# A change to a kernel

A Trainium2 kernel in Tile for eight cores. Each change is traced through the code before it is run; then its result is given, and at the end why.

## The reference

~~~python
import numpy as np
import jax
import jax.numpy as jnp
def _softmax(x, axis=-1):
    return jax.nn.softmax(x, axis=axis)
def _gelu(x):
    return jax.nn.gelu(x, approximate=True)
def _silu(x):
    return jax.nn.silu(x)
def _sigmoid(x):
    return jax.nn.sigmoid(x)
def _layernorm(x, axis=-1, eps=1e-5):
    m = jnp.mean(x, axis=axis, keepdims=True)
    v = jnp.var(x, axis=axis, keepdims=True)
    return (x - m) / jnp.sqrt(v + eps)
def _scatter_add(tgt, idx, src, axis=0):
    return tgt.at[idx].add(src)
def _segment_sum(src, seg, n):
    return jax.ops.segment_sum(src, seg, n)
kernel_name = 'mk_conv_seq_d1_conv_nchw512_a78a9c'
def setup_float32(seed: int = 0):
    np.random.seed(seed)
    _w = jnp.asarray
    def _rec_inputs():
        import jax
        import jax.numpy as jnp
        _gk = jax.random.key(0)
        x = -0.000125 + 0.9999 * jax.random.normal(jax.random.fold_in(_gk, 1), (4, 512, 128, 128), jnp.float32)
        return x
    x = _rec_inputs()
    def _L0_conv_setup():
        import jax, jax.numpy as jnp
        import numpy as np
        B, C, H, W = (4, 512, 128, 128)
        CQ = C // 8
        key = jax.random.key(0)
        ks = jax.random.split(key, 8)
        s = 0.05
        return {'x': jax.random.normal(ks[0], (B, C, H, W), jnp.float32), 'Wq': jax.random.normal(ks[1], (CQ, C), jnp.float32) * s, 'bq': jax.random.normal(ks[2], (CQ,), jnp.float32) * s, 'Wk': jax.random.normal(ks[3], (CQ, C), jnp.float32) * s, 'bk': jax.random.normal(ks[4], (CQ,), jnp.float32) * s, 'Wv': jax.random.normal(ks[5], (C, C), jnp.float32) * s, 'bv': jax.random.normal(ks[6], (C,), jnp.float32) * s, 'gamma': jax.random.uniform(ks[7], (1,), jnp.float32)}
    _L0_conv_all = _L0_conv_setup()
    _L0_conv_in = {k: v for k, v in _L0_conv_all.items() if k in ('Wq', 'bq', 'Wk', 'bk', 'Wv', 'bv', 'gamma', )}
    del _L0_conv_all
    return {
        "x": x,
        "L0_conv_Wq": _L0_conv_in["Wq"],
        "L0_conv_bq": _L0_conv_in["bq"],
        "L0_conv_Wk": _L0_conv_in["Wk"],
        "L0_conv_bk": _L0_conv_in["bk"],
        "L0_conv_Wv": _L0_conv_in["Wv"],
        "L0_conv_bv": _L0_conv_in["bv"],
        "L0_conv_gamma": _L0_conv_in["gamma"],
    }
def reference_float32(x, L0_conv_Wq, L0_conv_bq, L0_conv_Wk, L0_conv_bk, L0_conv_Wv, L0_conv_bv, L0_conv_gamma):
    import jax
    import jax.numpy as jnp
    def _L0_conv_ref(x, Wq, bq, Wk, bk, Wv, bv, gamma):
        import jax, jax.numpy as jnp
        import numpy as np
        B, C, H, W = (4, 512, 128, 128)
        CQ = C // 8
        q = jnp.einsum('oc,bchw->bohw', Wq, x) + bq[None, :, None, None]
        k = jnp.einsum('oc,bchw->bohw', Wk, x) + bk[None, :, None, None]
        v = jnp.einsum('oc,bchw->bohw', Wv, x) + bv[None, :, None, None]
        h = x.shape[2]
        energy_H = jnp.einsum('bchw,bciw->bhwi', q, k)
        diag = jnp.eye(h, dtype=bool)[:, None, :]
        energy_H = jnp.where(diag, -jnp.inf, energy_H)
        energy_W = jnp.einsum('bchw,bchj->bhwj', q, k)
        attn = jax.nn.softmax(jnp.concatenate([energy_H, energy_W], axis=-1), axis=-1)
        attn_H, attn_W = (attn[..., :h], attn[..., h:])
        out = jnp.einsum('bciw,bhwi->bchw', v, attn_H)
        out = out + jnp.einsum('bchj,bhwj->bchw', v, attn_W)
        return gamma[0] * out + x
    def _gn(v, G=32, eps=1e-5):
        B_, C_, H_, W_ = v.shape
        g = v.reshape(B_, G, C_ // G, H_, W_)
        m = jnp.mean(g, axis=(2, 3, 4), keepdims=True)
        s = jnp.var(g, axis=(2, 3, 4), keepdims=True)
        return ((g - m) / jnp.sqrt(s + eps)).reshape(v.shape)
    def _ln_c(v, eps=1e-6):
        m = jnp.mean(v, axis=1, keepdims=True)
        s = jnp.var(v, axis=1, keepdims=True)
        return (v - m) / jnp.sqrt(s + eps)
    def _ln_t(v, eps=1e-5):
        m = jnp.mean(v, axis=-1, keepdims=True)
        s = jnp.var(v, axis=-1, keepdims=True)
        return (v - m) / jnp.sqrt(s + eps)
    def _to_tokens(v):
        B_, C_, H_, W_ = v.shape
        return v.reshape(B_, C_, H_ * W_).transpose(0, 2, 1)
    def _from_tokens(t, like):
        B_, C_, H_, W_ = like.shape
        return t.transpose(0, 2, 1).reshape(B_, C_, H_, W_)
    x = _L0_conv_ref(x, L0_conv_Wq, L0_conv_bq, L0_conv_Wk, L0_conv_bk, L0_conv_Wv, L0_conv_bv, L0_conv_gamma)
    return x
_drawn_inputs = setup_float32
def setup_float32(seed=0):
    import zlib
    import numpy as np
    out = dict(_drawn_inputs(seed))
    spreads = {}
    factors = {}
    for name, (base, spread) in spreads.items():
        noise = np.random.default_rng([zlib.crc32(name.encode()), seed]).standard_normal(out[name].shape)
        drawn = base * np.exp(spread * noise) if base else spread * noise
        out[name] = jnp.asarray(drawn.astype(out[name].dtype))
    for name, factor in factors.items():
        out[name] = (out[name] * factor).astype(out[name].dtype)
    return out
def setup_inputs():
    return {k: jnp.asarray(v).astype(jnp.bfloat16) for k, v in setup_float32(0).items()}
def reference(**inputs):
    out = reference_float32(**{k: v.astype(jnp.float32) for k, v in inputs.items()})
    return jax.tree.map(lambda v: v.astype(jnp.bfloat16), out)
~~~

## The kernel

This version passes the check below.

~~~python
from concourse import bass, mybir
from concourse.libnrt import logical_to_physical_core_id, get_dma_mask_from_physical, PhysicalAddress
from concourse.masks import make_identity
BF = mybir.dt.bfloat16
F32 = mybir.dt.float32
ACTF = mybir.ActivationFunctionType
ALU = mybir.AluOpType
AX = mybir.AxisListType
GROUPS = [list(range(8))]
P = 128
def input_shard_spec():
    return {"x": (None, None, ("core_a", "core_b", "hbm"), None)}
def kernel(tc, ins, outs):
    nc = tc.nc
    x, out = ins["x"], outs[0]
    pid = nc.sync.partition_id()
    def gather(land, z, stream):
        with tc.collective(replica_groups=GROUPS, shared_outs=[land], sems=1,
                           stream=stream, alternate_barrier_sems=True) as cc:
            for arm in tc.SwitchCoreId([mybir.EngineType.Pool], n=256):
                r = arm.logical % 8
                me = arm.pa.phys
                def phys(s):
                    return logical_to_physical_core_id(arm.logical - r + s, arm.node_id_4) % 128
                if r == 0:
                    cc.wait_entry_barrier(synchronizes=[])
                    n = sum(get_dma_mask_from_physical(phys(s), me).bit_count() for s in range(1, 8))
                    cc.wait_inc(cc.sems[0], n, acquire=[land])
                else:
                    pa = PhysicalAddress.from_phys(phys(0))
                    cc.remote_dma(land[:, r - 1], z, remote_sem=cc.sems[0], pid=pa.pnc, routing_id=pa.rid,
                                  dma_engine_mask=get_dma_mask_from_physical(me, phys(0)))
    def alltoall(*moves):
        k = len(moves)
        dsts, srcs = [m[0] for m in moves], [m[1] for m in moves]
        swap = [len(d.shape) == 3 and d.shape[1] == 16 for d in dsts]
        pushed = nc.gpsimd.remote_dma_broadcast_local_sem_inc
        made = {}
        with tc.collective(replica_groups=GROUPS, shared_outs=dsts, shared_ins=srcs, sems=2 * k + 2, stream="x",
                           alternate_barrier_sems=True) as cc:
            landed, fetched, done, sent = cc.sems[:k], cc.sems[k:2 * k], cc.sems[2 * k], cc.sems[2 * k + 1]
            def transfers(m, to, mask, pnc, rid):
                key = (m, to, mask, pnc, rid)
                if key in made:
                    return made[key]
                d, s, _ = moves[m]
                engines = [e for e in range(16) if mask >> e & 1]
                def piece(a, b):
                    dst = bass.Dst(b) if rid is None else bass.Dst(b, rid=rid, pnc=pnc, write_sem=landed[m].sem)
                    return [bass.Src(a, pnc=pnc, read_sem=done.sem)], [dst]
                if swap[m]:
                    calls = []
                    for half in range(2):
                        lists = [[] for _ in engines]
                        for i in range(16):
                            p = 16 * to + i
                            lists[i % len(engines)] += [piece(s[p:p + 1, j], d[j:j + 1, i]) for j in range(8 * half, 8 * half + 8)]
                        calls.append([bass.RemoteDMATransfer(dma_engine_mask=1 << e, pieces=l) for e, l in zip(engines, lists)])
                else:
                    calls = [[bass.RemoteDMATransfer(dma_engine_mask=mask, pieces=[
                        piece(s[:, t, 256 * to:256 * to + 256], d[:, t, 0:256]) for t in range(2)])]]
                made[key] = calls
                return calls
            def n_fetch(mask):
                return [mask.bit_count() * (2 if w else 1) for w in swap]
            for arm in tc.SwitchCoreId([mybir.EngineType.Pool], n=256):
                r = arm.logical % 8
                me = arm.pa.phys
                def phys(s):
                    return logical_to_physical_core_id(arm.logical - r + s, arm.node_id_4) % 128
                if r == 0:
                    cc.wait_entry_barrier(synchronizes=[])
                    own = n_fetch(get_dma_mask_from_physical(phys(1), me))
                    reads = sum(own) + sum(sum(n_fetch(get_dma_mask_from_physical(phys(s), me))) for s in range(1, 8))
                    for m, d in enumerate(dsts):
                        cc.wait_inc(landed[m], 14 + own[m], acquire=[d])
                    cc.wait_inc(done, reads, acquire=[], acquire_for_writing=srcs)
                else:
                    pa = PhysicalAddress.from_phys(phys(0))
                    mask = get_dma_mask_from_physical(me, phys(0))
                    for m, (d, s, pat) in enumerate(moves):
                        cc.remote_dma_broadcast_einops(d, s, remote_sem=landed[m], rearrange=pat, local_sem=sent)
                    for m in range(k):
                        for call in transfers(m, r, mask, pa.pnc, None):
                            cc.remote_dma_fused(call, local_sem=fetched[m])
                        if r == 1:
                            for call in transfers(m, 0, mask, pa.pnc, pa.rid):
                                cc.remote_dma_fused(call, local_sem=sent)
                    n = n_fetch(mask)
                    for m, d in enumerate(dsts):
                        cc.wait_inc(landed[m], 14, acquire=[d])
                        cc.wait_inc(fetched[m], n[m], acquire=[d])
                    cc.wait_inc(sent, k * pushed + (sum(n) if r == 1 else 0), acquire=[], acquire_for_writing=srcs)
    with (
        tc.sbuf_pool(name="const", bufs=1) as cp,
        tc.sbuf_pool(name="xp", bufs=3) as xp,
        tc.sbuf_pool(name="vp", bufs=3) as vp,
        tc.sbuf_pool(name="dbl", bufs=2) as dp,
        tc.sbuf_pool(name="single", bufs=1) as sp,
        tc.sbuf_pool(name="small", bufs=2) as mp,
        tc.sbuf_pool(name="work", bufs=2) as wp,
        tc.sbuf_pool(name="land", bufs=2) as lp,
        tc.psum_pool(name="big", bufs=4) as pb,
        tc.psum_pool(name="pe", bufs=2) as pe,
        tc.psum_pool(name="pt", bufs=2) as pt,
    ):
        xt, vt, vot, oht, pr, pctt = {}, {}, {}, {}, {}, {}
        qkt = sp.tile([P, 2, 8, 16, 16], BF, name="qkt")
        qks, qkc = qkt[0:64], qkt[64:128]
        ident = cp.tile([P, P], BF, name="ident")
        negid = cp.tile([P, P], BF, name="negid")
        wqkT = cp.tile([P, 4, P], BF, name="wqkT")
        wvT = cp.tile([P, 4, 512], BF, name="wvT")
        bqk = cp.tile([P, 1], F32, name="bqk")
        gam = cp.tile([P, 1], F32, name="gam")
        gbv = cp.tile([P, 4], F32, name="gbv")
        bqkb = cp.tile([P, 1], BF, name="bqkb")
        gamb = cp.tile([P, 1], BF, name="gamb")
        bvb = cp.tile([P, 4], BF, name="bvb")
        def load_x(b):
            t = xp.tile([P, 2, 4, 1024], BF, name="xs")
            for G in range(2):
                for k in range(0, 4, 2):
                    nc.sync.dma_start(out=t[:, G, k:k + 2], in_=x[b, k * P:(k + 2) * P, 8 * G:8 * G + 8].rearrange("(k p) h w -> p k (h w)", p=P))
            xt[b] = t
        sa = vp.tile([P, 16, 256], BF, name="vrow")
        sb = vp.tile([P, 16, 256], BF, name="vrow")
        wqk = sb[:, 0:2].rearrange("p a c -> p (a c)")
        wv = sa[:].rearrange("p (m a) c -> p m (a c)", m=4)[:, :, 0:512]
        nc.scalar.dma_start(out=wqk[0:64], in_=ins["L0_conv_Wq"][:, :])
        nc.scalar.dma_start(out=wqk[64:128], in_=ins["L0_conv_Wk"][:, :])
        load_x(0)
        nc.scalar.dma_start(out=wv, in_=ins["L0_conv_Wv"].rearrange("(m p) c -> p m c", p=P))
        with nc.allow_non_contiguous_dma(reason="small"):
            nc.scalar.dma_start(out=bqkb[0:64], in_=ins["L0_conv_bq"].rearrange("(p o) -> p o", o=1))
            nc.scalar.dma_start(out=bqkb[64:128], in_=ins["L0_conv_bk"].rearrange("(p o) -> p o", o=1))
            nc.scalar.dma_start(out=bvb[:], in_=ins["L0_conv_bv"].rearrange("(m p) -> p m", p=P))
            nc.scalar.dma_start(out=gamb[:], in_=ins["L0_conv_gamma"].rearrange("(p o) -> p o", o=1).broadcast_to([P, 1]))
        make_identity(nc, ident[:])
        nc.vector.tensor_scalar_mul(negid[:], ident[:], -1e30)
        nc.vector.tensor_copy(bqk[:], bqkb[:])
        nc.vector.tensor_copy(gam[:], gamb[:])
        nc.vector.tensor_scalar(gbv[:], bvb[:], gam[:], None, op0=ALU.mult)
        tq = pt.tile([P, 4, P], BF, name="tps")
        for k in range(4):
            nc.tensor.transpose(tq[:, k], wqk[:, k * P:(k + 1) * P], ident[:])
        nc.vector.tensor_copy(wqkT[:], tq[:])
        for k in range(4):
            tv = pt.tile([P, 4, P], BF, name="tps")
            for m in range(4):
                nc.tensor.transpose(tv[:, m], wv[:, m, k * P:(k + 1) * P], ident[:])
            nc.vector.tensor_copy(wvT[:, k].rearrange("p (m c) -> p m c", m=4), tv[:])
        def qk_proj(b):
            xs = xt[b]
            qrow = sp.tile([64, 2048], BF, name="qrow")
            for g in range(4):
                ps = pb.tile([P, 512], F32, name="big")
                for k in range(4):
                    nc.tensor.matmul(ps[:], wqkT[:, k], xs[:, g // 2, k, (g % 2) * 512:(g % 2) * 512 + 512], start=(k == 0), stop=(k == 3))
                nc.scalar.activation(qrow[:, g * 512:(g + 1) * 512], ps[0:64], ACTF.Identity, bias=bqk[0:64])
                for t in range(2):
                    nc.vector.tensor_scalar(
                        qks[:, t, :, :, g * 4:(g + 1) * 4].rearrange("p s w h -> p h s w"),
                        ps[64 * t:64 * t + 64].rearrange("p (h s w) -> p h s w", h=4, s=8),
                        bqk[64 * t:64 * t + 64], None, op0=ALU.add)
            pr[b] = [qrow]
        def v_proj(u):
            b, f = u // 2, u % 2
            xs = xt[b]
            vt[u] = vp.tile([P, 16, 256], BF, name="vrow")
            for h2 in range(8):
                ps = pb.tile([P, 2, 256], F32, name="big")
                for i in range(2):
                    h = 2 * h2 + i
                    for k in range(4):
                        nc.tensor.matmul(ps[:, i], xs[:, h // 8, k, (h % 8) * P:(h % 8 + 1) * P], wvT[:, k, 256 * f:256 * f + 256],
                                         start=(k == 0), stop=(k == 3))
                nc.scalar.activation(vt[u][:, 2 * h2:2 * h2 + 2], ps[:], ACTF.Copy, scale=gam[:])
        def mv_qk():
            return (qkc.rearrange("p t r w h -> p t (r w h)"), qks.rearrange("p t r w h -> p t (r w h)"),
                    "R p t (S e) -> S p t (R e)")
        def mv_v(u):
            vot[u] = dp.tile([P, 16, 256], BF, name="vo")
            return (vot[u][:], vt[u][:], "R (S w) h c -> S (R h) w c")
        def mv_o(u):
            oht[u] = dp.tile([P, 16, 256], BF, name="ohr")
            return (oht[u][:], vot[u][:], "R (S h) w c -> S (R w) h c")
        def mv_st(b):
            sr = mp.tile([P, 16, 4], BF, name="sr")
            pr[b].append(sr)
            return (sr[:], pr[b][2][:], "R (S h) w c -> S (R w) h c")
        def col_weights(b):
            pct = sp.tile([P, 16, P], BF, name="pct")
            sc = mp.tile([P, 16, 4], BF, name="sc")
            lh = mp.tile([P, 16], F32, name="lh")
            nc.vector.memset(sc[:, :, 3:4], 0.0)
            for g in range(4):
                qcg = wp.tile([P, 4, 8, 16], BF, name="qcg")[64:128]
                nc.vector.tensor_copy(qcg, qkc[:, 0, :, 4 * g:4 * g + 4, :].rearrange("p r w h -> p w r h"))
                e = pe.tile([P, 4, P], F32, name="e")
                nc.tensor.matmul(e[:], negid[:], ident[:].unsqueeze(1).broadcast_to([P, 4, P]), start=True, stop=False)
                for i in range(4):
                    w = 4 * g + i
                    nc.tensor.matmul(e[:, i], qcg[:, i].rearrange("p r h -> p (r h)"), qkc[:, 1, :, w, :], start=False, stop=(i == 3))
                nc.vector.tensor_reduce(sc[:, 4 * g:4 * g + 4, 0], e[:], axis=AX.X, op=ALU.max, negate=True)
                pc = wp.tile([P, 4, P], BF, name="pc")
                for i in range(4):
                    w = 4 * g + i
                    nc.scalar.activation(pc[:, i], e[:, i], ACTF.Exp, bias=sc[:, w, 0:1], accum_out=lh[:, w:w + 1])
                tp = pt.tile([P, 4, P], BF, name="tps")
                for i in range(4):
                    nc.tensor.transpose(tp[:, i], pc[:, i], ident[:])
                nc.scalar.copy(pct[:, 4 * g:4 * g + 4], tp[:])
            nc.vector.tensor_copy(sc[:, :, 1], lh[:])
            nc.vector.tensor_tensor(sc[:, :, 2], lh[:], sc[:, :, 1], op=ALU.subtract)
            pr[b] += [pct, sc]
        def row_weights(b):
            qrow = pr[b][0]
            prow = sp.tile([P, 16, P], BF, name="prow")
            nmw = mp.tile([P, 16], F32, name="nmw")
            lw = mp.tile([P, 16], F32, name="lw")
            for g in range(4):
                e = pe.tile([P, 4, P], F32, name="e")
                for i in range(4):
                    h = 4 * g + i
                    kr = qks[:, 1, :, :, h].rearrange("p s w -> p (s w)")
                    nc.tensor.matmul(e[:, i], qrow[:, h * P:(h + 1) * P], kr, start=True, stop=True)
                nc.vector.tensor_reduce(nmw[:, 4 * g:4 * g + 4], e[:], axis=AX.X, op=ALU.max, negate=True)
                for i in range(4):
                    h = 4 * g + i
                    nc.scalar.activation(prow[:, h], e[:, i], ACTF.Exp, bias=nmw[:, h:h + 1], accum_out=lw[:, h:h + 1])
            pr[b] += [prow, nmw, lw]
        def column(u):
            pct, vo = pctt.get(u // 2) or pr[u // 2][1], vot[u]
            for w2 in range(8):
                ps = pb.tile([P, 2, 256], F32, name="big")
                for i in range(2):
                    w = 2 * w2 + i
                    nc.tensor.matmul(ps[:, i], pct[:, w], vo[:, w], start=True, stop=True)
                if w2 % 4 != 3:
                    nc.scalar.copy(vo[:, 2 * w2:2 * w2 + 2], ps[:])
                else:
                    nc.vector.tensor_copy(vo[:, 2 * w2:2 * w2 + 2], ps[:])
        def combine(b):
            _, _, _, sr, prow, nmw, lw = pr[b]
            lhr = mp.tile([P, 16], F32, name="lhr")
            nm = mp.tile([P, 16], F32, name="nm")
            ab = mp.tile([P, 2, 16], F32, name="ab")
            den = mp.tile([P, 2, 16], F32, name="den")
            rl = mp.tile([P, 16], F32, name="rl")
            nmr = sr[:, :, 0]
            nc.vector.tensor_tensor(lhr[:], sr[:, :, 1], sr[:, :, 2], op=ALU.add)
            nc.vector.tensor_tensor(nm[:], nmr, nmw[:], op=ALU.min)
            nc.vector.tensor_tensor(ab[:, 0], nm[:], nmr, op=ALU.subtract)
            nc.vector.tensor_tensor(ab[:, 1], nm[:], nmw[:], op=ALU.subtract)
            nc.scalar.activation(ab[:], ab[:], ACTF.Exp)
            nc.vector.tensor_tensor(den[:, 0], ab[:, 0], lhr[:], op=ALU.mult)
            nc.vector.tensor_tensor(den[:, 1], ab[:, 1], lw[:], op=ALU.mult)
            nc.vector.tensor_tensor(rl[:], den[:, 0], den[:, 1], op=ALU.add)
            nc.vector.reciprocal(rl[:], rl[:])
            nc.vector.tensor_tensor(ab[:], ab[:], rl[:].unsqueeze(1).broadcast_to([P, 2, 16]), op=ALU.mult)
            dg = sp.tile([P, 16, P], BF, name="dg")
            pwt = sp.tile([P, 16, P], BF, name="pwt")
            for g in range(4):
                tp = pt.tile([P, 4, P], BF, name="tps")
                for i in range(4):
                    h = 4 * g + i
                    nc.vector.tensor_scalar(prow[:, h], prow[:, h], ab[:, 1, h:h + 1], None, op0=ALU.mult)
                    nc.vector.tensor_scalar(dg[:, h], ident[:], ab[:, 0, h:h + 1], None, op0=ALU.mult)
                    nc.tensor.transpose(tp[:, i], prow[:, h], ident[:])
                nc.scalar.copy(pwt[:, 4 * g:4 * g + 4], tp[:])
            pctt[b] = pr[b][1]
            pr[b] = (dg, pwt)
        def final(u, G):
            b, f = u // 2, u % 2
            ohr, xs, vrow = oht[u], xt[b], vt[u]
            dg, pwt = pr[b]
            for g in (2 * G, 2 * G + 1):
                for m in range(2):
                    ps = pb.tile([P, 512], F32, name="big")
                    for i in range(4):
                        h = 4 * g + i
                        nc.tensor.matmul(ps[:, i * P:(i + 1) * P], vrow[:, h, m * P:(m + 1) * P], pwt[:, h], start=True, stop=False)
                        nc.tensor.matmul(ps[:, i * P:(i + 1) * P], ohr[:, h, m * P:(m + 1) * P], dg[:, h], start=False, stop=True)
                    k = 2 * f + m
                    xv = xs[:, G, k, (g % 2) * 512:(g % 2) * 512 + 512]
                    nc.vector.scalar_tensor_tensor(xv, ps[:], gbv[:, k:k + 1], xv, op0=ALU.add, op1=ALU.add)
        def emit(u, G):
            b, f = u // 2, u % 2
            zs = xt[b][:, G, 2 * f:2 * f + 2]
            land = lp.tile([P, 7, 2, 1024], BF, name="land")
            gather(land[:], zs, f"z{G}")
            ov = out[b, 256 * f:256 * f + 256].rearrange("(k p) h w -> p k (h w)", p=P)
            for r in range(8):
                o = r * 2048 + G * 1024
                nc.sync.dma_start(out=ov[:, :, o:o + 1024], in_=zs if r == 0 else land[:, r - 1], cond=(pid == 0), cond_hint=True)
        qk_proj(0)
        alltoall(mv_qk())
        load_x(1)
        v_proj(0)
        alltoall(mv_v(0))
        load_x(2)
        v_proj(1)
        col_weights(0)
        alltoall(mv_v(1), mv_st(0))
        row_weights(0)
        column(0)
        alltoall(mv_o(0))
        for u in range(8):
            b, f = u // 2, u % 2
            if u + 2 < 8:
                if f == 0:
                    qk_proj(b + 1)
                    v_proj(u + 2)
                    alltoall(mv_qk(), mv_v(u + 2))
                else:
                    v_proj(u + 2)
                    col_weights(b + 1)
                    alltoall(mv_v(u + 2), mv_st(b + 1))
                    row_weights(b + 1)
            if f == 0:
                combine(b)
            final(u, 0)
            emit(u, 0)
            final(u, 1)
            if u + 1 < 8:
                column(u + 1)
                alltoall(mv_o(u + 1))
            emit(u, 1)
            if u == 1:
                load_x(3)
~~~

## The check

Each version is built for the chip and then run in the instruction-level simulator with its race detector on. The run must end, and the outputs must be finite and agree with the reference within bounds. A version can fail by a data race, a semaphore race, a deadlock, NaN or inf, wrong values, a read of memory that it has not written, or a refusal by the build. The simulator fills memory that was never written with NaN and refuses most reads of bytes that still belong to an earlier tile. Tile gives a tile its slot at its first write; tiles of one tag take their slots in the order in which the code first writes them, while other ready work may be reordered; a deadlock over slots is found when the kernel is built. The race detector takes semaphore waits and drains, with what follows from them, as order. Queue order serves between TensorE's matmuls and transposes, except in the row-tile case below; on another engine it does not order a compute instruction's write after an earlier compute instruction's read, whatever the distance. It also counts as data races, when nothing orders them, two engines on one PSUM bank and 32-partition quadrant, reads included; two matmuls from different row tiles of one tiling mode into one bank and quadrant; and two Pool instructions in which different Q7 cores both read or both write the same 16 partitions, the cores being counted from each operand's start partition. A wait on an engine's compute instruction covers its earlier compute instructions. Most reads of SBUF or PSUM bytes last written under another tensor's name are refused, padding included.

## Change 1, to the kernel above

~~~diff
--- before.py
+++ after.py
@@ -30,14 +30,16 @@
                     pa = PhysicalAddress.from_phys(phys(0))
                     cc.remote_dma(land[:, r - 1], z, remote_sem=cc.sems[0], pid=pa.pnc, routing_id=pa.rid,
                                   dma_engine_mask=get_dma_mask_from_physical(me, phys(0)))
+    made_any = []
     def alltoall(*moves):
         k = len(moves)
         dsts, srcs = [m[0] for m in moves], [m[1] for m in moves]
         swap = [len(d.shape) == 3 and d.shape[1] == 16 for d in dsts]
         pushed = nc.gpsimd.remote_dma_broadcast_local_sem_inc
         made = {}
-        with tc.collective(replica_groups=GROUPS, shared_outs=dsts, shared_ins=srcs, sems=2 * k + 2, stream="x",
+        with tc.collective(replica_groups=GROUPS, shared_outs=dsts, shared_ins=srcs, sems=2 * k + 2 if made_any else 60, stream="x",
                            alternate_barrier_sems=True) as cc:
+            made_any.append(1)
             landed, fetched, done, sent = cc.sems[:k], cc.sems[k:2 * k], cc.sems[2 * k], cc.sems[2 * k + 1]
             def transfers(m, to, mask, pnc, rid):
                 key = (m, to, mask, pnc, rid)
@@ -107,6 +109,7 @@
         xt, vt, vot, oht, pr, pctt = {}, {}, {}, {}, {}, {}
         qkt = sp.tile([P, 2, 8, 16, 16], BF, name="qkt")
         qks, qkc = qkt[0:64], qkt[64:128]
+        z0 = cp.tile([P, 2, 1024], BF, name="z0")
         ident = cp.tile([P, P], BF, name="ident")
         negid = cp.tile([P, P], BF, name="negid")
         wqkT = cp.tile([P, 4, P], BF, name="wqkT")
@@ -123,10 +126,10 @@
                 for k in range(0, 4, 2):
                     nc.sync.dma_start(out=t[:, G, k:k + 2], in_=x[b, k * P:(k + 2) * P, 8 * G:8 * G + 8].rearrange("(k p) h w -> p k (h w)", p=P))
             xt[b] = t
-        sa = vp.tile([P, 16, 256], BF, name="vrow")
-        sb = vp.tile([P, 16, 256], BF, name="vrow")
-        wqk = sb[:, 0:2].rearrange("p a c -> p (a c)")
-        wv = sa[:].rearrange("p (m a) c -> p m (a c)", m=4)[:, :, 0:512]
+        sa = vp.tile([P, 2, 16 * P], BF, name="vrow")
+        sb = vp.tile([P, 2, 16 * P], BF, name="vrow")
+        wqk = sb[:, 0, 0:512]
+        wv = sa[:, 0].rearrange("p (m c) -> p m c", m=4)
         nc.scalar.dma_start(out=wqk[0:64], in_=ins["L0_conv_Wq"][:, :])
         nc.scalar.dma_start(out=wqk[64:128], in_=ins["L0_conv_Wk"][:, :])
         load_x(0)
@@ -150,6 +153,16 @@
             for m in range(4):
                 nc.tensor.transpose(tv[:, m], wv[:, m, k * P:(k + 1) * P], ident[:])
             nc.vector.tensor_copy(wvT[:, k].rearrange("p (m c) -> p m c", m=4), tv[:])
+        units = [(0, 0, 128), (0, 128, 128), (0, 256, 256)] + [(b, 256 * f, 256) for b in range(1, 4) for f in range(2)]
+        halves = {}
+        def unit_tile(pool, name, u):
+            if u == 1:
+                t = halves[name]
+            else:
+                t = halves[name] = pool.tile([P, 2, 16 * P], BF, name=name)
+            if u < 2:
+                return t[:, u].rearrange("p (h c) -> p h c", h=16)
+            return t[:].rearrange("p a f -> p (a f)").rearrange("p (h c) -> p h c", h=16)
         def qk_proj(b):
             xs = xt[b]
             qrow = sp.tile([64, 2048], BF, name="qrow")
@@ -164,27 +177,28 @@
                         ps[64 * t:64 * t + 64].rearrange("p (h s w) -> p h s w", h=4, s=8),
                         bqk[64 * t:64 * t + 64], None, op0=ALU.add)
             pr[b] = [qrow]
-        def v_proj(u):
-            b, f = u // 2, u % 2
-            xs = xt[b]
-            vt[u] = vp.tile([P, 16, 256], BF, name="vrow")
-            for h2 in range(8):
-                ps = pb.tile([P, 2, 256], F32, name="big")
-                for i in range(2):
-                    h = 2 * h2 + i
+        def v_proj(u, G):
+            b, c0, W = units[u]
+            xs, n = xt[b], 512 // W
+            if G == 0:
+                vt[u] = unit_tile(vp, "vrow", u)
+            for hg in range(8 * G // n, 8 * (G + 1) // n):
+                ps = pb.tile([P, n, W], F32, name="big")
+                for i in range(n):
+                    h = n * hg + i
                     for k in range(4):
-                        nc.tensor.matmul(ps[:, i], xs[:, h // 8, k, (h % 8) * P:(h % 8 + 1) * P], wvT[:, k, 256 * f:256 * f + 256],
+                        nc.tensor.matmul(ps[:, i], xs[:, h // 8, k, (h % 8) * P:(h % 8 + 1) * P], wvT[:, k, c0:c0 + W],
                                          start=(k == 0), stop=(k == 3))
-                nc.scalar.activation(vt[u][:, 2 * h2:2 * h2 + 2], ps[:], ACTF.Copy, scale=gam[:])
+                nc.scalar.activation(vt[u][:, n * hg:n * hg + n], ps[:], ACTF.Copy, scale=gam[:])
         def mv_qk():
             return (qkc.rearrange("p t r w h -> p t (r w h)"), qks.rearrange("p t r w h -> p t (r w h)"),
                     "R p t (S e) -> S p t (R e)")
         def mv_v(u):
-            vot[u] = dp.tile([P, 16, 256], BF, name="vo")
-            return (vot[u][:], vt[u][:], "R (S w) h c -> S (R h) w c")
+            vot[u] = unit_tile(dp, "vo", u)
+            return (vot[u], vt[u], "R (S w) h c -> S (R h) w c")
         def mv_o(u):
-            oht[u] = dp.tile([P, 16, 256], BF, name="ohr")
-            return (oht[u][:], vot[u][:], "R (S h) w c -> S (R w) h c")
+            oht[u] = unit_tile(dp, "ohr", u)
+            return (oht[u], vot[u], "R (S h) w c -> S (R w) h c")
         def mv_st(b):
             sr = mp.tile([P, 16, 4], BF, name="sr")
             pr[b].append(sr)
@@ -231,16 +245,17 @@
                     nc.scalar.activation(prow[:, h], e[:, i], ACTF.Exp, bias=nmw[:, h:h + 1], accum_out=lw[:, h:h + 1])
             pr[b] += [prow, nmw, lw]
         def column(u):
-            pct, vo = pctt.get(u // 2) or pr[u // 2][1], vot[u]
-            for w2 in range(8):
-                ps = pb.tile([P, 2, 256], F32, name="big")
-                for i in range(2):
-                    w = 2 * w2 + i
+            b, c0, W = units[u]
+            pct, vo, n = pctt.get(b) or pr[b][1], vot[u], 512 // W
+            for wg in range(16 // n):
+                ps = pb.tile([P, n, W], F32, name="big")
+                for i in range(n):
+                    w = n * wg + i
                     nc.tensor.matmul(ps[:, i], pct[:, w], vo[:, w], start=True, stop=True)
-                if w2 % 4 != 3:
-                    nc.scalar.copy(vo[:, 2 * w2:2 * w2 + 2], ps[:])
+                if wg % 4 != 3:
+                    nc.scalar.copy(vo[:, n * wg:n * wg + n], ps[:])
                 else:
-                    nc.vector.tensor_copy(vo[:, 2 * w2:2 * w2 + 2], ps[:])
+                    nc.vector.tensor_copy(vo[:, n * wg:n * wg + n], ps[:])
         def combine(b):
             _, _, _, sr, prow, nmw, lw = pr[b]
             lhr = mp.tile([P, 16], F32, name="lhr")
@@ -272,60 +287,84 @@
             pctt[b] = pr[b][1]
             pr[b] = (dg, pwt)
         def final(u, G):
-            b, f = u // 2, u % 2
+            b, c0, W = units[u]
             ohr, xs, vrow = oht[u], xt[b], vt[u]
             dg, pwt = pr[b]
             for g in (2 * G, 2 * G + 1):
-                for m in range(2):
+                for m in range(W // P):
                     ps = pb.tile([P, 512], F32, name="big")
                     for i in range(4):
                         h = 4 * g + i
                         nc.tensor.matmul(ps[:, i * P:(i + 1) * P], vrow[:, h, m * P:(m + 1) * P], pwt[:, h], start=True, stop=False)
                         nc.tensor.matmul(ps[:, i * P:(i + 1) * P], ohr[:, h, m * P:(m + 1) * P], dg[:, h], start=False, stop=True)
-                    k = 2 * f + m
+                    k = c0 // P + m
                     xv = xs[:, G, k, (g % 2) * 512:(g % 2) * 512 + 512]
-                    nc.vector.scalar_tensor_tensor(xv, ps[:], gbv[:, k:k + 1], xv, op0=ALU.add, op1=ALU.add)
+                    zv = z0[:, G, (g % 2) * 512:(g % 2) * 512 + 512] if u == 0 else xv
+                    nc.vector.scalar_tensor_tensor(zv, ps[:], gbv[:, k:k + 1], xv, op0=ALU.add, op1=ALU.add)
+            emit(u, G)
         def emit(u, G):
-            b, f = u // 2, u % 2
-            zs = xt[b][:, G, 2 * f:2 * f + 2]
-            land = lp.tile([P, 7, 2, 1024], BF, name="land")
-            gather(land[:], zs, f"z{G}")
-            ov = out[b, 256 * f:256 * f + 256].rearrange("(k p) h w -> p k (h w)", p=P)
+            b, c0, W = units[u]
+            nk = W // P
+            zs = z0[:, G:G + 1] if u == 0 else xt[b][:, G, c0 // P:c0 // P + nk]
+            if G == 0:
+                land = lp.tile([P, 7, 2048], BF, name="land")[:, :, 0:nk * 1024].rearrange("p r (k f) -> p r k f", k=nk)
+            else:
+                land = nc.dram_tensor(f"land{u}", [7, P, nk, 1024], BF).ap().rearrange("r p k f -> p r k f")
+            gather(land, zs, f"z{G}")
+            ov = out[b, c0:c0 + W].rearrange("(k p) h w -> p k (h w)", p=P)
             for r in range(8):
                 o = r * 2048 + G * 1024
                 nc.sync.dma_start(out=ov[:, :, o:o + 1024], in_=zs if r == 0 else land[:, r - 1], cond=(pid == 0), cond_hint=True)
+        def V(u):
+            v_proj(u, 0)
+            v_proj(u, 1)
+        def F(u):
+            final(u, 0)
+            final(u, 1)
         qk_proj(0)
         alltoall(mv_qk())
         load_x(1)
-        v_proj(0)
+        V(0)
         alltoall(mv_v(0))
         load_x(2)
-        v_proj(1)
+        V(1)
         col_weights(0)
         alltoall(mv_v(1), mv_st(0))
         row_weights(0)
         column(0)
         alltoall(mv_o(0))
-        for u in range(8):
-            b, f = u // 2, u % 2
-            if u + 2 < 8:
-                if f == 0:
-                    qk_proj(b + 1)
-                    v_proj(u + 2)
-                    alltoall(mv_qk(), mv_v(u + 2))
-                else:
-                    v_proj(u + 2)
-                    col_weights(b + 1)
-                    alltoall(mv_v(u + 2), mv_st(b + 1))
-                    row_weights(b + 1)
-            if f == 0:
-                combine(b)
-            final(u, 0)
-            emit(u, 0)
-            final(u, 1)
-            if u + 1 < 8:
-                column(u + 1)
-                alltoall(mv_o(u + 1))
-            emit(u, 1)
-            if u == 1:
-                load_x(3)
+        v_proj(2, 0)
+        combine(0)
+        F(0)
+        column(1)
+        alltoall(mv_o(1))
+        v_proj(2, 1)
+        alltoall(mv_v(2))
+        F(1)
+        qk_proj(1)
+        alltoall(mv_qk())
+        column(2)
+        alltoall(mv_o(2))
+        V(3)
+        alltoall(mv_v(3))
+        F(2)
+        load_x(3)
+        for b in range(1, 4):
+            u = 2 * b + 1
+            col_weights(b)
+            V(u + 1)
+            alltoall(mv_v(u + 1), mv_st(b))
+            row_weights(b)
+            column(u)
+            alltoall(mv_o(u))
+            combine(b)
+            if b < 3:
+                qk_proj(b + 1)
+                alltoall(mv_qk())
+            F(u)
+            column(u + 1)
+            alltoall(mv_o(u + 1))
+            if b < 3:
+                V(u + 2)
+                alltoall(mv_v(u + 2))
+            F(u + 1)
~~~

### Trace

1. The diff, hunk by hunk.
 - `alltoall`: the first call asks for 60 semaphores in stream "x", later ones for `2 * k + 2`.
 - `z0`, [P,2,1024] bf16, joins pool `const`.
 - `sa`, `sb`: shape [P,2,2048]; `wqk` and `wv` become views of row 0.
 - `units`, `unit_tile`: nine units, 0 and 1 being 128 channels wide and sharing one tile of tags `vrow`, `vo`, `ohr`.
 - `v_proj`, `column`, `final`: widths from `units`; `final(0)` writes `z0`.
 - `emit`: G=0 lands in tag `land`, G=1 in a new DRAM tensor `land{u}`.
 - The schedule is rewritten by hand.

2. Space. Does `z0` fit? Bytes per partition: const 256+256+1024+4096 and six small tiles padded to 32, 5824; xp 3×16384 = 49152; vp 24576; dp 2×(8192+8192) = 32768; sp 8192+5×4096 = 28672; mp 2×896 = 1792; wp 4096; land 2×28672 = 57344. That is 204224. With `z0`'s 4096 it is 208320. The Trainium skill's SBUF page leaves about 208 KiB after the DMA scratch. About 4,500 bytes remain.

3. Weight views. `wv = sa[:, 0]` has 2048 elements, split into m=4 by c=512, which is what the Wv load writes and the transposes read. `wqk` is 512 columns, written by the two loads on partitions 0-63 and 64-127. Both are written whole before they are read.

4. Widths. Unit 0: W=128, n=4, `hg` runs 0..1 for G=0 (h 0..7) and 2..3 for G=1 (h 8..15). Unit 2: W=256, n=2, `hg` 0..3 and 4..7. The PSUM tile is 4×128×4 = 2048 bytes, or 2×256×4, one bank either way. Each slice finishes its four-matmul group before the next `start`, so clearing has_written bits over the bank overwrites no open sum. `column` runs `wg` 0..3 or 0..7 and covers w 0..15.

5. Exchange of half units. `vot[0]` is [128,16,128], so `swap` stays true; pieces `s[p:p+1, j]` and `d[j:j+1, i]` are [1,128] on both sides. The counts 14 and `n_fetch` depend on masks and moves, not on c. Does unit 1's arrival in `t[:, 1]` touch unit 0? Unit 0 uses `t[:, 0]`; the 4096-byte halves are disjoint.

6. Slots, `vrow` (3): sa, sb, T01, then T2 and T3 in the weight slots after the transposes. T4 (`V(4)`, b=1) needs T01, last read by `F(1)`, earlier in the code. T5 needs T2, last read by `F(2)`; T6 needs T3, last read by `F(3)`, before `V(6)`; T8 (b=3) needs T5, read by `F(5)`: in b=3 `V(8)` follows b=2's `F(5)`. No cycle.

7. Slots, `vo` (2): T3 needs T01, last read by `alltoall(mv_o(1))`; T4 needs T2, read by `mv_o(2)`; T8 needs T6, sent by `mv_o(6)` at the end of b=2. `ohr` (2): T3 needs T01 (`F(1)`), T4 needs T2 (`F(2)`), T8 needs T6 (`F(6)`). All precede. `halves[name]` is set by u=0 before u=1 takes it, for each of the three names.

8. Single-buffer tiles. `qk_proj(1)` rewrites `qks` after `row_weights(0)`, and `mv_qk` rewrites `qkc` after `col_weights(0)`. In the loop `qk_proj(b+1)` also follows both. `pct`: `col_weights(1)` follows `column(2)`. `dg`, `pwt`: `combine(1)` follows `F(2)`, `combine(2)` follows `F(4)`. `pr[b]` before `combine` has seven members: qrow, pct, sc, sr, prow, nmw, lw, matching the unpack. `column(1)` finds `pctt[0]`.

9. Does `final` overwrite x still needed? `F(0)` runs between `v_proj(2, 0)` and `v_proj(2, 1)`, and its output goes to `z0`, leaving `xs` raw. `F(1)` writes k=1 after `v_proj(2, 1)`. Unit 2 writes k=2,3. For b=1, `V(4)` precedes `F(3)`. In b=3, `V(8)` precedes `F(7)`. `qk_proj(b)` precedes all finals of b. `load_x(3)` takes x0's slot after `F(2)`.

10. `z0` halves: G=0 and G=1 are each written once and sent once, shape [P,1,1024]; `land` for nk=1 is [P,7,1,1024], and `ov` slices agree. Nothing rewrites `z0`.

11. Landing in DRAM. `land{u}` is [7,P,nk,1024] viewed as p r k f; `land[:, r - 1]` is [P,nk,1024], the shape of `zs`. Each name is used once, so no reuse race exists. Who writes before core 0 reads? Core r writes block r-1 for r=1..7, all seven; `cc.wait_inc(cc.sems[0], n, acquire=[land])` stands before the sync DMA that reads them. Can a remote DMA target HBM? The skill's hang page mentions a remote DMA into HBM, which it counts as the semaphore write that ends it. How the builder resolves a peer's DRAM address, and whether it tracks a raw DRAM tensor as it does a tile, is in lines not printed. The printed lines give matching shapes and an acquire on that same AP.

12. Sixty semaphores. The first collective still slices `landed`, `fetched`, `done`, `sent` from the first four. The skill gives 256 per core; 60 leaves room beside Tile's 27 and two one-semaphore streams. Later k=2 calls ask for six. No wait value changes. How a stream hands out its set is not printed.

13. Pool order. Every core traces the same sequence of collectives, all arms in the same order; `emit` now follows each `final` on every core alike. Streams z0 and z1 each carry nine gathers. G=0 landings use two slots freed by the sync stores, which depend on nothing later.

14. Weighing. Dependences, slots, shapes and space all close. The riskiest new access is the remote write into `land{u}` in DRAM and its read on the sync queue; the line that orders it is `cc.wait_inc(cc.sems[0], n, acquire=[land])`. A build refusal of that destination or of the 60 semaphores is the main remaining risk. The forecast is a pass.

Verdict before the run: it passes the check (chance of passing: 66 in 100).

### Result

The version passed the check.

## Why change 1 passed

A near version gave wrong values:

~~~text
AssertionError: relative error 2.440927e-02 > 2e-2
assert 0.024409274838027933 < 0.02
~~~

From that version to this one:

~~~diff
--- before.py
+++ after.py
@@ -110,4 +110,5 @@
         qkt = sp.tile([P, 2, 8, 16, 16], BF, name="qkt")
         qks, qkc = qkt[0:64], qkt[64:128]
+        z0 = cp.tile([P, 2, 1024], BF, name="z0")
         ident = cp.tile([P, P], BF, name="ident")
         negid = cp.tile([P, P], BF, name="negid")
@@ -299,10 +300,11 @@
                     k = c0 // P + m
                     xv = xs[:, G, k, (g % 2) * 512:(g % 2) * 512 + 512]
-                    nc.vector.scalar_tensor_tensor(xv, ps[:], gbv[:, k:k + 1], xv, op0=ALU.add, op1=ALU.add)
+                    zv = z0[:, G, (g % 2) * 512:(g % 2) * 512 + 512] if u == 0 else xv
+                    nc.vector.scalar_tensor_tensor(zv, ps[:], gbv[:, k:k + 1], xv, op0=ALU.add, op1=ALU.add)
             emit(u, G)
         def emit(u, G):
             b, c0, W = units[u]
             nk = W // P
-            zs = xt[b][:, G, c0 // P:c0 // P + nk]
+            zs = z0[:, G:G + 1] if u == 0 else xt[b][:, G, c0 // P:c0 // P + nk]
             if G == 0:
                 land = lp.tile([P, 7, 2048], BF, name="land")[:, :, 0:nk * 1024].rearrange("p r (k f) -> p r k f", k=nk)
~~~

The weakest place is the schedule `v_proj(2, 0)`, `combine(0)`, `F(0)`, …, `v_proj(2, 1)`. Unit 2's value projection is split, and unit 0's final runs in between. `v_proj(2, 1)` covers h 8 to 15, so it multiplies `xs[:, 1, k, …]` for k 0 to 3 by `wvT`. The reference needs raw x there.

Unit 0 has c0=0 and W=128, so `final(0, 1)` computes k=0, G=1, which is one of those four blocks. The line `zv = z0[:, G, …] if u == 0 else xv` sends the result to `z0`, and `zs = z0[:, G:G + 1] if u == 0 else …` makes `emit` send and store it from there. `xs` stays raw until `F(1)`, which comes after `v_proj(2, 1)`. Later batches project both halves before their finals.

The near version differs only in `z0`, `zv` and `zs`. There `F(0)` writes its output over x in place, so the second half of unit 2's projection takes output for channels 0 to 127. Tile keeps that write and read in program order, so no race appears, only finite wrong numbers. That fits the message, `2.440927e-02 > 2e-2`. The rule comes from the code: the reference computes v from the unmodified x.

The trace in hindsight. The forecast was right. Step 9 decided it: "its output goes to `z0`, leaving `xs` raw", with `F(1)` after `v_proj(2, 1)`; the near version's run confirms that this was the live hazard. Step 2 recounts to 208320 bytes, about 4,500 below the limit of about 208 KiB. Steps 6 to 8 recount correctly on slots and order. Step 11 on the builder's handling of a remote write into the raw DRAM tensor, and step 12 on how a stream hands out semaphores, rested on left-out lines; the pass settles both for the build and the simulator. Neither version is shown on a chip: not run.

To carry over. When a projection is split and an in-place final of the same batch is moved between its halves, list which k and G blocks of x the later half still reads, and check that the final writes elsewhere; Tile's ordering does not restore an overwritten input.
